# A change to a kernel

A Trainium2 kernel in raw Bass for eight cores. Each change is traced through the code before it is run; then its result is given, and at the end why.

## The inputs

The reference program's inputs, by name, type and shape, before any split over the cores:

~~~text
x: float32 [32, 128, 128]
ctx_1024: float32 [32, 128, 128]
mask_BxSxS2_ik1: int32 [32, 128, 128]
L0_attn_phazor_init_re: float32 [128]
L0_attn_phazor_init_im: float32 [128]
L0_attn_phazor_angle: float32 [128]
L0_attn_ln_minus_ln_phazor_abs: float32 [128]
L0_attn_last_conv_re: float32 [128]
L0_attn_last_conv_im: float32 [128]
L0_attn_ln_phazor_scale: float32 [128]
L0_xattn_Wq: float32 [128, 128]
L0_xattn_bq: float32 [128]
L0_xattn_Wk: float32 [128, 128]
L0_xattn_bk: float32 [128]
L0_xattn_Wv: float32 [128, 128]
L0_xattn_bv: float32 [128]
L0_xattn_Wo: float32 [128, 128]
L0_xattn_bo: float32 [128]
L0_ffn_w_gate: float32 [352, 128]
L0_ffn_w_up: float32 [352, 128]
L0_ffn_w_down: float32 [128, 352]
~~~

## The kernel

This version passes the check below. Parts that the changes do not touch are left out, as marked.

~~~python
from contextlib import ExitStack
import numpy as np
import concourse.bass as bass
from concourse import mybir
F32 = mybir.dt.float32
BF16 = mybir.dt.bfloat16
I32 = mybir.dt.int32
ALU = mybir.AluOpType
ACT = mybir.ActivationFunctionType
AX_X = mybir.AxisListType.X
CORES = 8
P = 128
BATCH = 32
B = BATCH // CORES
S = 128
D = 128
H = 16
DK = D // H
G = 4
NG = H // G
F = 352
NT = -(-F // P)
FT = [(c, min(P, F - c)) for c in range(0, F, P)]
WCOLS = 2 * NT * P + F
BLOCK = 16
NX, NB, NW = D // BLOCK, F // BLOCK, WCOLS // BLOCK
EPS = 1e-5
# ... lines 28 to 33 stand in the diff
TWO_PI = 6.283185307179586
TURN = 6.283185
ROUND = 1.5 * 2.0 ** 23
# ... lines 37 to 39 left out
Q_GATHERS = ((0, 1), (1, 2), (2, B))
# ... lines 41 to 43 left out
STEPS = S + 1
PAR = 7
EARLY = PAR + STEPS + P
LATE = 4 * D + 3 + D + H
def build_decoder(nc, x, early, late, ctx, mask, wf, out):
    with ExitStack() as stack:
        def sb(name, shape, dt=F32):
            return stack.enter_context(nc.sbuf_tensor(name, shape, dt))
        def each(name, shape, dt=F32):
            return [sb(f"{name}{b}", shape, dt) for b in range(B)]
        def sem(name):
            return stack.enter_context(nc.semaphore(name))
        bank = [stack.enter_context(nc.psum_tensor(f"bank{i}", [P, 512], F32)) for i in range(8)]
        X = sb("X", [P, B, D])
        EARLY_SB = sb("EARLY_SB", [P, EARLY])
        LATE_SB = sb("LATE_SB", [P, LATE])
        CTXT = sb("CTXT", [P, B * S])
# ... lines 61 to 64 left out
        IF = EARLY_SB[:, PAR + STEPS:EARLY]
        WT = LATE_SB[:, 0:4 * D].rearrange("p (j d) -> p j d", j=4)
# ... lines 67 to 87 left out
        ST1, ST2, ST3 = (each(f"ST{i}_", [P, 6]) for i in (1, 2, 3))
        MV1, MV2, MV3 = (each(f"MV{i}_", [P, 2]) for i in (1, 2, 3))
        VE1, VE2, VE3 = (each(f"VE{i}_", [P, 1]) for i in (1, 2, 3))
        RS1, RS2, RS3 = (each(f"RS{i}_", [P, 1]) for i in (1, 2, 3))
        XN1 = each("XN1_", [P, D])
        U = each("U", [P, 2, S])
        W = each("W", [P, 2, S])
        M = each("M", [P, 2, S])
        X1 = each("X1_", [P, D])
        X1B = each("X1B", [P, D])
        XN2 = each("XN2_", [P, D])
        XT = each("XT", [P, S])
        QPARTS = sb("QPARTS", [P, 3, B * S], BF16)
        KPARTS = sb("KPARTS", [P, 3, B * S], BF16)
        QS = sb("QS", [P, HL, B * S], BF16)
        KS = sb("KS", [P, HL, B * S], BF16)
        BQK = sb("BQK", [P, 2])
        VZ = sb("VZ", [P, B, H, 32])
        MB = sb("MB", [P, B * S], BF16)
        NM = each("NM", [P, H])
        MS = each("MS", [P, MROWS, H], BF16)
        MT = each("MT", [MROWS * H, S], BF16)
        PT = [[[sb(f"PT{i}_{r}{e}", [P, G * S]) for e in range(2)] for r in range(2)] for i in range(2)]
        OT = each("OT", [P, 2 * S])
        RZ = each("RZ", [P, H])
# ... lines 113 to 119 stand in the diff
        GG = each("GG", [P, F])
        HH = each("HH", [P, F])
        HQ = each("HQ", [P, F])
        HQT = each("HQT", [P, NT, S])
        OUT = each("OUT", [P, D])
        WFQ = sb("WFQ", [P, WCOLS])
        WGU = sb("WGU", [P, 2, F])
        WD = sb("WD", [P, NT, D])
        class Fp4:
            def __init__(self, name, width):
                n = width // BLOCK
                self.n = n
                self.max, self.nudged, self.minus_scale, self.inv = (
                    sb(f"{name}_{part}", [P, n]) for part in ("max", "nudged", "minus_scale", "inv"))
# ... lines 134 to 137 left out
        q_x = [Fp4(f"q_x{b}", D) for b in range(B)]
        q_h = [Fp4(f"q_h{b}", F) for b in range(B)]
# ... lines 140 to 148 left out
        warmed = sem("warmed")
        act_table = sem("act_table")
# ... lines 151 to 157 stand in the diff
        k_done, v_done, q_done = sem("k_done"), sem("v_done"), sem("q_done")
        kp1_ready, kp2_ready, kp3_ready = (sem(f"k{n}_ready") for n in ("p1", "p2", "p3"))
# ... lines 160 to 168 left out
        s_done, max_done, m1_ready, m2_ready = (sem(n) for n in ("s_done", "max_done", "m1_ready", "m2_ready"))
        mT_done, mt_ready = sem("mT_done"), sem("mt_ready")
        st_done, exp_done, pv_done, ot_ready, oT_done = (
            sem(n) for n in ("st_done", "exp_done", "pv_done", "ot_ready", "oT_done"))
        rz_ready, on_ready, onT_done, ont_ready = (sem(n) for n in ("rz_ready", "on_ready", "onT_done", "ont_ready"))
        x2_done, x2_ready = sem("x2_done"), sem("x2_ready")
# ... lines 175 to 187 stand in the diff
        xn1T_ps, x1_ps, xT_ps = bank[5][:, 0:S], bank[6][:, 0:D], bank[7][:, 0:S]
# ... lines 189 to 197 stand in the diff
        def half(e):
            return slice(e * TILE, (e + 1) * TILE)
# ... lines 200 to 205 left out
        def _(sp):
            def load(dst, src, arrived):
                sp.dma_start(dst, src).then_inc(arrived, 16)
            def gather_k(c):
                part = K_PARTS[c]
                sp.wait_ge(ks_clear, 1)
                sp.wait_ge((kp1_ready, kp2_ready, kp3_ready)[part], 1)
                sp.dma_start(KS[c:P:DK, :, :], KPARTS[:, part, :]).then_inc(ks_in, 16)
            def gather_q(n, c):
                part, (first, end) = Q_PARTS[c], Q_GATHERS[n]
                cols = slice(first * S, end * S)
                sp.wait_ge(qs_clear, 1)
# ... lines 218 to 224 stand in the diff
            load(CTXT[:], ctx, ctx_in)
            load(LATE_SB[:], late, late_in)
            load(MI[:], mask, mask_in)
            load(X[:, 2:B, :], x[:, 2:B, :], x_in[2])
# ... lines 229 to 255 left out
            sp.wait_ge(out_stored, 16 * B)
        @block.gpsimd
        def _(pool):
# ... lines 259 to 268 left out
            def carry_decay():
                pool.wait_ge(carry_steps, 2)
                pool.tensor_tensor(carry[:], carry_sum[:], mag[:], ALU.mult).then_inc(carry_ready, 1)
            def bias_o(b):
                pool.wait_ge(x1_ready, b + 1)
                pool.wait_ge(late_in, 16)
                pool.tensor_tensor(X1B[b][:], X1[b][:], BO, ALU.add).then_inc(x1b_ready, 1)
# ... lines 276 to 295 left out
            parts = [(0, NT * P), (NT * P, 2 * NT * P), (2 * NT * P, WCOLS)]
            def weights(j, step):
                c0, c1 = parts[j]
                w, n0, n1 = slice(c0, c1), c0 // BLOCK, c1 // BLOCK
                n = n1 - n0
                if step == 0:
                    pool.wait_ge(w_inv, 1)
                    pool.tensor_tensor(blocks(q_w.norm[:, w]), blocks(WF[:, w]), spread(q_w.inv[:, n0:n1], n),
                                       ALU.mult).then_inc(w_norm, 1)
                elif step == 1:
                    pool.wait_ge(w_magic, j + 1)
                    pool.tensor_tensor(q_w.sum[:, w], q_w.norm[:, w], q_w.magic[:, w], ALU.add).then_inc(w_sum, 1)
                elif step == 2:
                    pool.wait_ge(w_sum, j + 1)
                    pool.tensor_tensor(q_w.grid[:, w], q_w.magic[:, w], q_w.sum[:, w], ALU.subtract)\
                        .then_inc(w_grid, 1)
                else:
                    pool.wait_ge(w_grid, j + 1)
                    pool.wait_ge(w_scale, 1)
# ... lines 315 to 335 stand in the diff
            power1(1)
            clear_v(0)
# ... lines 338 to 379 left out
        def _(act):
# ... lines 381 to 386 left out
            def decay_powers():
                act.wait_ge(decay_steps, 1)
                act.activation(col[:, 2:3], col[:, 1:2], ACT.Exp).then_inc(act_table, 1)
                act.activation(mag[:], steps[:, 1:STEPS], ACT.Exp, scale=col[:, 1:2]).then_inc(act_table, 1)
# ... lines 391 to 396 left out
            def identity():
                act.activation(IB[:], IF, ACT.Identity).then_inc(ib_ready, 1)
            def minus_identity():
                act.activation(minus_IB[:], IF, ACT.Identity, scale=-1.0).then_inc(ni_ready, 1)
            def first_x():
                act.dma_start(X[:, 0:1, :], x[:, 0:1, :]).then_inc(x_in[0], 16)
            def forward_terms():
                act.wait_ge(act_table, 4)
                act.wait_ge(gate_steps, 2)
                act.activation(ab_tmp[:], wave[:, :, 0:S], ACT.Identity, scale=GC[:, 1:2]).then_inc(forward_steps, 1)
# ... lines 407 to 411 left out
            def take_bias():
                act.wait_ge(bias_done, 1)
                act.activation(BQK[:], bias_ps, ACT.Identity).then_inc(bias_ready, 1)
            def keys():
                act.wait_ge(k_done, 1)
                act.wait_ge(bias_ready, 1)
                act.activation(KPARTS[:, 0, :], k_ps, ACT.Identity, bias=bk).then_inc(kp1_ready, 1)
            def values():
# ... lines 420 to 423 left out
                for e in range(2):
                    act.activation(vz[:, :, e, DK * e:DK * (e + 1)], v[:, :, e, :], ACT.Identity).then_inc(v_ready, 1)
            def selector():
                act.wait_ge(late_in, 16)
                act.activation(SEL[:], heads[0:MROWS * H], ACT.Identity).then_inc(sel_ready, 1)
            def keys_second():
                act.wait_ge(k_less, 1)
                act.activation(KPARTS[:, 1, :], k_ps, ACT.Identity, bias=bk).then_inc(kp2_ready, 1)
            def keys_third():
                act.wait_ge(k_less, 2)
                act.activation(KPARTS[:, 2, :], k_ps, ACT.Identity, bias=bk).then_inc(kp3_ready, 1)
            def take_x1(b):
                act.wait_ge(stat2, b + 1)
                act.activation(X1[b][:], x1_ps, ACT.Identity).then_inc(x1_ready, 1)
            def take_xT(b):
                act.wait_ge(xT_done, b + 1)
                act.activation(XT[b][:], xT_ps, ACT.Identity).then_inc(xt_ready, 1)
            def take_q(b):
                act.wait_ge(q_done, b + 1)
                act.activation(QPARTS[:, 0, row(b)], q_ps, ACT.Identity, bias=bq).then_inc(qp1_ready, 1)
            def second_q(b):
                act.wait_ge(q_less, 2 * b + 1)
                act.activation(QPARTS[:, 1, row(b)], q_ps, ACT.Identity, bias=bq).then_inc(qp2_ready, 1)
            def third_q(b):
                act.wait_ge(q_less, 2 * b + 2)
# ... lines 449 to 458 stand in the diff
                act.activation(MT[b][:], mT_ps, ACT.Identity).then_inc(mt_ready, 1)
            def exps(b, r, e):
# ... lines 461 to 463 left out
                act.activation(PT[b % 2][r][e][:], bank[2 + e][:], ACT.Exp, scale=SCALE).then_inc(exp_done, 1)
            def take_o(b):
                act.wait_ge(pv_done, b + 1)
                act.activation(OT[b][:], pv_ps, ACT.Identity).then_inc(ot_ready, 1)
            def take_on(b):
# ... lines 469 to 487 stand in the diff
                act.wait_ge(w_norm, j + 1)
# ... lines 489 to 501 stand in the diff
            decay_powers()
            identity()
# ... lines 504 to 543 left out
            weights_abs(2)
            exps(1, 0, 0)
# ... lines 546 to 551 stand in the diff
            take_o(1)
            exps(2, 0, 0)
            exps(2, 0, 1)
# ... lines 555 to 560 stand in the diff
            take_mT(3)
            take_o(2)
            exps(3, 0, 0)
            exps(3, 0, 1)
            take_on(2)
            absolute_x(1)
            take_xq(0)
# ... lines 568 to 573 stand in the diff
            gate(1)
            absolute_x(2)
            take_on(3)
            absolute_h(0)
            take_x2(3)
            take_xq(2)
# ... lines 580 to 582 left out
            take_out(0)
# ... lines 584 to 588 left out
            take_out(1)
            take_h(2)
# ... lines 591 to 597 stand in the diff
                dve.wait_ge(early_in, 16)
                dve.scalar_tensor_tensor(col[:, 3:4], par[:, 4:5], 1.0 / TWO_PI, par[:, 6:7], ALU.mult, ALU.mult)\
                    .then_inc(turn_steps, 1)
            def whole_turns():
                dve.wait_ge(turn_steps, 1)
                dve.tensor_scalar(col[:, 4:5], col[:, 3:4], ROUND, ROUND, ALU.add, ALU.subtract).then_inc(turn_steps, 1)
            def part_turns():
                dve.wait_ge(turn_steps, 2)
                dve.tensor_tensor(col[:, 5:6], col[:, 3:4], col[:, 4:5], ALU.subtract).then_inc(turn_steps, 1)
            def angles():
                dve.wait_ge(turn_steps, 3)
                dve.tensor_scalar(ang[:, 0, :], steps, col[:, 5:6], 0.25, ALU.mult, ALU.add).then_inc(turn_steps, 1)
                dve.tensor_scalar(ang[:, 1, :], steps, col[:, 5:6], None, ALU.mult).then_inc(turn_steps, 1)
            def whole_angles():
                dve.wait_ge(turn_steps, 5)
                dve.tensor_scalar(rnd[:], ang[:], ROUND, ROUND, ALU.add, ALU.subtract).then_inc(turn_steps, 1)
            def part_angles():
                dve.wait_ge(turn_steps, 6)
                dve.tensor_tensor(ang[:], ang[:], rnd[:], ALU.subtract).then_inc(turn_steps, 1)
# ... lines 617 to 620 left out
            def decays():
                dve.wait_ge(act_table, 2)
                dve.tensor_scalar(DECAY[:], steps[:, 0:S].unsqueeze(1).broadcast_to([P, 2, S]), 1.0, col[:, 2:3],
                                  ALU.min, ALU.mult).then_inc(decay_steps, 1)
            def phazor_gate():
                dve.wait_ge(act_table, 2)
                dve.tensor_scalar(col[:, 6:7], col[:, 2:3], -1.0, 1.0, ALU.mult, ALU.add).then_inc(gate_steps, 1)
            def gate_factors():
                dve.wait_ge(gate_steps, 1)
                dve.tensor_scalar(GC[:], par[:, 0:4], col[:, 6:7], None, ALU.mult).then_inc(gate_steps, 1)
            cos, sin = wave[:, 0, :], wave[:, 1, :]
            def forward_cos():
                dve.wait_ge(forward_steps, 1)
                dve.scalar_tensor_tensor(AB[:, 0, :], cos[:, 0:S], GC[:, 0:1], ab_tmp[:, 1, :],
                                         ALU.mult, ALU.subtract).then_inc(ab_ready, 1)
            def forward_sin():
                dve.wait_ge(forward_steps, 1)
                dve.scalar_tensor_tensor(AB[:, 1, :], sin[:, 0:S], GC[:, 0:1], ab_tmp[:, 0, :],
                                         ALU.mult, ALU.add).then_inc(ab_ready, 1)
            def carry_cos():
                dve.wait_ge(carry_steps, 1)
                dve.scalar_tensor_tensor(carry_sum[:], cos[:, 1:STEPS], GC[:, 2:3], carry_tmp[:],
                                         ALU.mult, ALU.subtract).then_inc(carry_steps, 1)
# ... lines 644 to 646 left out
            def add_eps(b, mv, ve, mv_done, ve_done):
                dve.wait_ge(mv_done, b + 1)
                dve.tensor_scalar(ve[b][:], mv[b][:, 1:2], EPS, None, ALU.add).then_inc(ve_done, 1)
            def stats1(b):
                dve.wait_ge(x_in[min(b, 2)], 16)
                dve.bn_stats(ST1[b][:], X[:, b, :]).then_inc(stat1, 1)
# ... lines 653 to 656 left out
            def stats2(b):
                dve.wait_ge(x1_done, b + 1)
                dve.bn_stats(ST2[b][:], x1_ps).then_inc(stat2, 1)
            def aggregate2(b):
                aggregate(b, ST2, MV2, stat2, mv2)
# ... lines 662 to 669 stand in the diff
                add_eps(b, MV3, VE3, mv3, ve3)
            def norm1(b):
                dve.wait_ge(rs1, b + 1)
                dve.tensor_scalar(XN1[b][:], X[:, b, :], MV1[b][:, 0:1], RS1[b][:], ALU.subtract, ALU.mult)\
                    .then_inc(xn1_ready, 1)
            def turn_back(b):
                dve.wait_ge(xn1T_done, b + 1)
                dve.wait_ge(act_table, 4)
                dve.tensor_tensor(U[b][:], xn1T_ps.unsqueeze(1).broadcast_to([P, 2, S]), wave[:, :, 0:S],
                                  ALU.mult).then_inc(u_ready, 1)
            def scan(b):
                dve.wait_ge(u_ready, b + 1)
                dve.wait_ge(decay_steps, 2)
                dve.tensor_tensor_scan(W[b][:].rearrange("p c s -> p (c s)"), DECAY[:].rearrange("p c s -> p (c s)"),
                                       U[b][:].rearrange("p c s -> p (c s)"), 0.0, ALU.mult, ALU.add)\
                    .then_inc(w_ready, 1)
            def turn_forward(b):
                dve.wait_ge(w_ready, b + 1)
                dve.wait_ge(ab_ready, 2)
                dve.tensor_tensor(M[b][:], W[b][:], AB[:], ALU.mult).then_inc(m_ready, 1)
# ... lines 690 to 699 left out
            def weights_inverse():
                dve.wait_ge(w_nudged, 1)
                dve.reciprocal(q_w.inv[:], q_w.nudged[:]).then_inc(w_inv, 1)
# ... lines 703 to 708 left out
            def maxima(b, r, e):
                dve.wait_ge(s_done, 2 * b + r + 1)
                dve.tensor_reduce(NM[b][:, 2 * G * r + e:2 * G * (r + 1):2],
                                  bank[e][:].rearrange("p (j k) -> p j k", j=G),
                                  AX_X, ALU.max).then_inc(max_done, 1)
            def max_first(b):
                dve.wait_ge(max_done, NG * (b + 1))
                dve.tensor_scalar(MS[b][:, 0, :], NM[b][:], -1.0, None, ALU.mult).then_inc(m1_ready, 1)
            def max_second(b):
                dve.wait_ge(m1_ready, b + 1)
                dve.scalar_tensor_tensor(MS[b][:, 1, :], NM[b][:], -1.0, MS[b][:, 0, :], ALU.mult, ALU.subtract)\
# ... lines 720 to 726 left out
            def normalise(b):
                dve.wait_ge(rz_ready, b + 1)
                dve.tensor_tensor(ON[b][:].rearrange("p (t e d) -> p t e d", e=2, d=DK),
                                  o[:, :, 0:16].rearrange("p t (e d) -> p t e d", e=2),
                                  RZ[b][:].rearrange("p (t e) -> p t e", e=2).unsqueeze(3)
                                  .broadcast_to([P, H // 2, 2, DK]), ALU.mult).then_inc(on_ready, 1)
            def norm2(b):
                dve.wait_ge(rs2, b + 1)
# ... lines 735 to 784 stand in the diff
            exponent()
            part_turns()
# ... lines 787 to 863 left out
            stats3(0)
            aggregate3(0)
            max_first(2)
            max_second(2)
# ... lines 868 to 874 stand in the diff
            maxima(3, 1, 0)
            maxima(3, 1, 1)
            quantise_x(0, 1)
            quantise_x(0, 2)
            quantise_x(0, 3)
            max_first(3)
            max_second(3)
# ... lines 882 to 891 stand in the diff
            quantise_x(1, 1)
            quantise_x(1, 2)
# ... lines 894 to 899 stand in the diff
            eps3(2)
            gated(0)
            hidden(0)
# ... lines 903 to 909 stand in the diff
            quantise_x(2, 2)
            normalise(3)
            quantise_x(2, 3)
            gated(1)
            quantise_x(2, 4)
# ... lines 915 to 928 stand in the diff
            gated(2)
            quantise_x(3, 2)
            hidden(2)
            quantise_x(3, 3)
            quantise_h(2, 0)
# ... lines 934 to 945 stand in the diff
            quantise_h(3, 1)
            quantise_h(3, 2)
# ... lines 948 to 954 stand in the diff
                if when == 'queries turned':
                    pe.wait_ge(xt_ready, b)
                if when == 'weights taken':
                    pe.wait_ge(xt_ready, B)
                    pe.wait_ge(wd_ready, NT)
                if when == 'scores done':
                    pe.wait_ge(exp_done, NG * B)
                spare = bank[7] if when in ('queries turned', 'weights taken') else bank[2]
# ... lines 963 to 965 left out
            def turn_x(b):
# ... lines 967 to 970 left out
                pe.transpose(xn1T_ps, XN1[b][:], IF).then_inc(xn1T_done, 1)
# ... lines 972 to 983 left out
            def turn_x2(b):
# ... lines 985 to 987 left out
                pe.transpose(xT_ps, XN2[b][:], IF).then_inc(xT_done, 1)
            def by_half(dst, w, src):
                for e in range(2):
                    mm = pe.matmul(dst[half(e), :], w[:, e:P:2], src, start=True, stop=True)
                return mm
            def order_bias():
                pe.wait_ge(late_in, 16)
                by_half(bias_ps, IF, LATE_SB[:, 4 * D:4 * D + 2]).then_inc(bias_done, 1)
# ... lines 996 to 1001 left out
            def less_q(b, part):
                pe.wait_ge((qp1_ready, qp2_ready)[part], b + 1)
                pe.matmul(q_ps, minus_IB[:], QPARTS[:, part, row(b)], start=False, stop=True,
                          skip_group_check=True).then_inc(q_less, 1)
            def less_k(part):
                pe.wait_ge((kp1_ready, kp2_ready)[part], 1)
                pe.wait_ge(ni_ready, 1)
                pe.matmul(k_ps, minus_IB[:], KPARTS[:, part, :], start=False, stop=True,
                          skip_group_check=True).then_inc(k_less, 1)
# ... lines 1011 to 1014 left out
            def project_v():
                for b in range(B):
                    mm = pe.matmul(v_ps[:, row(b)], CTXT[:, row(b)], WT[:, 2, :], start=True, stop=True)
                mm.then_inc(v_done, 1)
            def scores(b, r):
# ... lines 1020 to 1037 left out
                for j in range(G):
                    for e in range(2):
                        mm = pe.matmul(bank[e][:, j * S:(j + 1) * S], QS[half(e), G * r + j, row(b)],
# ... lines 1041 to 1050 left out
            def scores_T(b, r):
                n = 2 * b + r
                for e in range(2):
                    if n >= 1:
                        pe.wait_ge(exp_done, 2 * n - 1 + e)
# ... lines 1056 to 1062 left out
            def less_max(b, r):
# ... lines 1064 to 1066 left out
                for e in range(2):
                    for j in range(G):
                        h = 2 * (G * r + j) + e
                        mm = pe.matmul(bank[2 + e][:, j * S:(j + 1) * S],
                                       SEL[:, h:h + 1].broadcast_to([MROWS * H, S]), MT[b][:],
                                       start=False, stop=(j == G - 1), skip_group_check=True)
                mm.then_inc(st_done, 1)
            def weigh_v(b, r):
                pe.wait_ge(exp_done, NG * b + 2 * r + 2)
                if r == 0 and b == 0:
                    pe.wait_ge(qp3_ready, B)
                elif r == 0:
                    pe.wait_ge(x2_ready, b)
                for e in range(2):
                    for t in range(4):
                        h = 8 * r + 2 * t + e
                        mm = pe.matmul(pv_ps[32 * t:32 * (t + 1), r * S:(r + 1) * S], VZ[:, b, h, :],
                                       PT[b % 2][r][e][:, t * S:(t + 1) * S], start=(e == 0), stop=(e == 1),
                                       skip_group_check=True, tile_position=(0, 32 * t))
                if r == 1:
                    mm.then_inc(pv_done, 1)
            def turn_o(b):
                pe.wait_ge(ot_ready, b + 1)
                for r in range(2):
                    mm = pe.transpose(oT_ps[:, r * S:(r + 1) * S], OT[b][:, r * S:(r + 1) * S], IF)
                mm.then_inc(oT_done, 1)
            def turn_on(b):
                pe.wait_ge(on_ready, b + 1)
                pe.transpose(onT_ps, ON[b][:], IF).then_inc(onT_done, 1)
            def project_o(b):
                pe.wait_ge(x1b_ready, b + 1)
                pe.wait_ge(ont_ready, b + 1)
                pe.matmul(x2_ps, IF, X1B[b][:], start=True, stop=False, skip_group_check=True)
                pe.matmul(x2_ps, ONT[b][:], WT[:, 3, :], start=False, stop=True, skip_group_check=True)\
                    .then_inc(x2_done, 1)
            def turn_weights():
                pe.wait_ge(u_ready, B)
# ... lines 1104 to 1147 stand in the diff
            keep_warm(4, 'start')
            turn_x(1)
# ... lines 1150 to 1252 left out
            down(0)
# ... lines 1254 to 1260 left out
            down(1)
            keep_warm(2, 'scores done')
            turn_h(2)
            keep_warm(3, 'scores done')
            down(2)
# ... lines 1266 to 1272 stand in the diff
           L0_ffn_w_gate, L0_ffn_w_up, L0_ffn_w_down):
    import concourse.bacc as bacc
# ... lines 1275 to 1277 left out
    for j, v in enumerate((L0_attn_phazor_init_re, L0_attn_phazor_init_im, L0_attn_last_conv_re,
# ... lines 1279 to 1284 left out
    by_dim = np.arange(D).reshape(H, DK).T.reshape(-1)
    for j, w in enumerate((arr(L0_xattn_Wq)[by_dim], arr(L0_xattn_Wk)[by_dim], L0_xattn_Wv, L0_xattn_Wo)):
        late[:, j * D:(j + 1) * D] = arr(w).T
    late[:, 4 * D] = arr(L0_xattn_bq)[by_dim]
    late[:, 4 * D + 1] = arr(L0_xattn_bk)[by_dim]
    late[:, 4 * D + 2] = arr(L0_xattn_bv)
# ... lines 1291 to 1293 left out
    for side, w in enumerate((L0_ffn_w_gate, L0_ffn_w_up)):
        for j, (c, rows) in enumerate(FT):
            at = (side * NT + j) * P
# ... lines 1297 to 1302 left out
    for c in range(CORES):
        rows = slice(c * B, (c + 1) * B)
# ... lines 1305 to 1316 left out
~~~

## The check

Each version is built for the chip and then run in the instruction-level simulator with its race detector on. The run must end, and the outputs must be finite and agree with the reference within bounds. A version can fail by a data race, a semaphore race, a deadlock, NaN or inf, wrong values, a read of memory that it has not written, or a refusal by the build. The simulator fills memory that was never written with NaN and refuses most reads of bytes that still belong to an earlier tile.

## Change 1, to the kernel above

~~~diff
--- before.py
+++ after.py
@@ -28,6 +28,7 @@
 SCALE = DK ** -0.5
 MASKED = -float(2 ** 60)
 TINY_SCALE = 1e-12
+TURNED = (0, 1, 2)
 TIE_DOWN = 1.0 + 2.0 ** -22
 MAGIC_UNIT = 2.0 ** 22
 LEAST_MAGIC = MAGIC_UNIT * (1.0 + 2.0 ** -7)
@@ -113,7 +114,7 @@
         ON = each("ON", [P, D])
         ONT = each("ONT", [P, S])
         X2 = each("X2_", [P, D])
-        XN3 = each("XN3_", [P, D])
+        XC = each("XC", [P, D])
         XQ = each("XQ", [P, D])
         XQT = each("XQT", [P, S])
         SG = each("SG", [P, F])
@@ -151,7 +152,8 @@
         ab_ready, carry_ready = sem("ab_ready"), sem("carry_ready")
         stat1, mv1, ve1, rs1, xn1_ready = (sem(n) for n in ("stat1", "mv1", "ve1", "rs1", "xn1_ready"))
         stat2, mv2, ve2, rs2, xn2_ready = (sem(n) for n in ("stat2", "mv2", "ve2", "rs2", "xn2_ready"))
-        stat3, mv3, ve3, rs3, xn3_ready = (sem(n) for n in ("stat3", "mv3", "ve3", "rs3", "xn3_ready"))
+        stat3, mv3, ve3, rs3 = (sem(n) for n in ("stat3", "mv3", "ve3", "rs3"))
+        xc_ready = [sem(f"xc_ready{b}") for b in range(B)]
         xn1T_done, u_ready, w_ready, m_ready = (sem(n) for n in ("xn1T_done", "u_ready", "w_ready", "m_ready"))
         x1_done, x1_ready, x1b_ready = sem("x1_done"), sem("x1_ready"), sem("x1b_ready")
         xT_done, xt_ready = sem("xT_done"), sem("xt_ready")
@@ -175,13 +177,16 @@
         w_max, w_nudged, w_scale, w_inv, w_norm, w_abs, w_magic, w_sum, w_grid, wfq_ready = (
             sem(f"w_{n}") for n in ("max", "nudged", "scale", "inv", "norm", "abs", "magic", "sum", "grid", "q_ready"))
         wT_done, wgu_ready, wd_ready = sem("wT_done"), sem("wgu_ready"), sem("wd_ready")
+        x_scaled, h_scaled = ([sem(f"{n}_scaled{b}") for b in range(B)] for n in "xh")
         x_stage = [sem(f"x_stage{b}") for b in range(B)]
         h_stage = [sem(f"h_stage{b}") for b in range(B)]
         xq_ready, hq_ready = ([sem(f"{n}q_ready{b}") for b in range(B)] for n in "xh")
         xqT_done, xqt_ready = sem("xqT_done"), sem("xqt_ready")
+        gate_done = sem("gate_done")
         gu_done, sg_ready, gg_ready, hh_ready = sem("gu_done"), sem("sg_ready"), sem("gg_ready"), sem("hh_ready")
         hT_done, hqt_ready = sem("hT_done"), sem("hqt_ready")
         down_done, out_ready = sem("down_done"), sem("out_ready")
+        last_hqt_ready, last_out_ready = sem("last_hqt_ready"), sem("last_out_ready")
         out_stored = sem("out_stored")
         k_ps, v_ps = bank[0][:], bank[1][:]
         q_ps, bias_ps = bank[4][:, 0:S], bank[4][:, S:S + 2]
@@ -189,9 +194,11 @@
         mT_ps = bank[6][0:MROWS * H, 384:384 + S // 2].bitcast(BF16)
         pv_ps, oT_ps = bank[4][:, 0:2 * S], bank[4][:, 2 * S:4 * S]
         onT_ps, x2_ps = bank[4][:, 0:S], bank[4][:, S:2 * S]
-        gate_ps, xqT_ps = bank[5][:, 0:F], bank[5][:, F:F + S]
-        up_ps = bank[6][:, 0:F]
-        hT_ps, down_ps = bank[7][:, 0:NT * S], bank[7][:, NT * S:NT * S + D]
+        gate_ps, xqT_ps = ([bank[i][:, c] for i in (5, 5, 5, 3)] for c in (slice(0, F), slice(F, F + S)))
+        up_ps = [bank[i][:, 0:F] for i in (6, 6, 6, 1)]
+        hT_ps = [[bank[i][:, c:c + S] for i, c in at] for at in
+                 [((7, 0), (7, S), (7, 2 * S))] * (B - 1) + [((0, 0), (0, S), (1, 0))]]
+        down_ps = [bank[7][:, NT * S:NT * S + D]] * (B - 1) + [bank[6][:, 0:D]]
         def row(b):
             return slice(b * S, (b + 1) * S)
         bq, bk = BQK[:, 0:1], BQK[:, 1:2]
@@ -218,7 +225,10 @@
                 sp.wait_ge((qp1_ready, qp2_ready, qp3_ready)[part], end)
                 sp.dma_start(QS[c:P:DK, :, cols], QPARTS[:, part, cols]).then_inc(qs_in[n], 16)
             def store(b):
-                sp.wait_ge(out_ready, b + 1)
+                if b < B - 1:
+                    sp.wait_ge(out_ready, b + 1)
+                else:
+                    sp.wait_ge(last_out_ready, 1)
                 sp.dma_start(out[b], OUT[b][:]).then_inc(out_stored, 16)
             load(EARLY_SB[:], early, early_in)
             load(X[:, 1:2, :], x[:, 1:2, :], x_in[1])
@@ -315,21 +325,22 @@
                     pool.tensor_tensor(blocks(WFQ[:, w]), blocks(q_w.grid[:, w]), spread(q_w.minus_scale[:, n0:n1], n),
                                        ALU.mult).then_inc(wfq_ready, 1)
             def divide(q, stage, src):
-                pool.wait_ge(stage, 4)
+                pool.wait_ge(stage, 3)
                 pool.tensor_tensor(blocks(q.norm[:]), blocks(src[:]), spread(q.inv[:], q.n), ALU.mult)\
                     .then_inc(stage, 1)
-            def rescale(q, stage, dst, dst_ready):
-                pool.wait_ge(stage, 8)
+            def rescale(q, stage, scaled, dst, dst_ready):
+                pool.wait_ge(stage, 7)
+                pool.wait_ge(scaled, 1)
                 pool.tensor_tensor(blocks(dst[:]), blocks(q.grid[:]), spread(q.minus_scale[:], q.n), ALU.mult)\
                     .then_inc(dst_ready, 1)
             def divide_x(b):
-                divide(q_x[b], x_stage[b], XN3[b])
+                divide(q_x[b], x_stage[b], XC[b])
             def rescale_x(b):
-                rescale(q_x[b], x_stage[b], XQ[b], xq_ready[b])
+                rescale(q_x[b], x_stage[b], x_scaled[b], XQ[b], xq_ready[b])
             def divide_h(b):
                 divide(q_h[b], h_stage[b], HH[b])
             def rescale_h(b):
-                rescale(q_h[b], h_stage[b], HQ[b], hq_ready[b])
+                rescale(q_h[b], h_stage[b], h_scaled[b], HQ[b], hq_ready[b])
             pool.wait_ge(pool_const, 2)
             clear_q()
             power1(0)
@@ -449,10 +460,10 @@
                 act.activation(QPARTS[:, 2, row(b)], q_ps, ACT.Identity, bias=bq).then_inc(qp3_ready, 1)
             def take_weights():
                 act.wait_ge(wT_done, 1)
-                act.activation(WGU[:, 0, :], gate_ps, ACT.Identity).then_inc(wgu_ready, 1)
-                act.activation(WGU[:, 1, :], up_ps, ACT.Identity).then_inc(wgu_ready, 1)
+                act.activation(WGU[:, 0, :], gate_ps[0], ACT.Identity).then_inc(wgu_ready, 1)
+                act.activation(WGU[:, 1, :], up_ps[0], ACT.Identity).then_inc(wgu_ready, 1)
                 for j, (c, rows) in enumerate(FT):
-                    act.activation(WD[0:rows, j, :], hT_ps[0:rows, j * D:(j + 1) * D], ACT.Identity)\
+                    act.activation(WD[0:rows, j, :], hT_ps[0][j][0:rows, :], ACT.Identity)\
                         .then_inc(wd_ready, 1)
             def take_mT(b):
                 act.wait_ge(mT_done, b + 1)
@@ -469,19 +480,24 @@
                 act.wait_ge(onT_done, b + 1)
                 act.activation(ONT[b][:], onT_ps, ACT.Identity, bias=bv).then_inc(ont_ready, 1)
             def take_x2(b):
-                act.wait_ge(x2_done, b + 1)
+                act.wait_ge(stat3, b + 1)
                 act.activation(X2[b][:], x2_ps, ACT.Identity).then_inc(x2_ready, 1)
+            def turned(b):
+                act.wait_ge(mv3, b + 1)
+                act.wait_ge(x2_ready, b + 1)
+                act.activation(XC[b][:], X2[b][:], ACT.Identity, bias=MV3[b][:, 0:1], scale=-1.0)\
+                    .then_inc(xc_ready[b], 1)
             def take_xq(b):
                 act.wait_ge(xqT_done, b + 1)
-                act.activation(XQT[b][:], xqT_ps, ACT.Identity).then_inc(xqt_ready, 1)
+                act.activation(XQT[b][:], xqT_ps[b], ACT.Identity).then_inc(xqt_ready, 1)
             def gate(b):
-                act.wait_ge(gu_done, b + 1)
-                act.activation(SG[b][:], gate_ps, ACT.Tanh, scale=0.5).then_inc(sg_ready, 1)
+                act.wait_ge(gate_done, b + 1)
+                act.activation(SG[b][:], gate_ps[b], ACT.Tanh, scale=0.5).then_inc(sg_ready, 1)
             def absolute_x(b):
-                act.wait_ge(x_stage[b], 5)
+                act.wait_ge(x_stage[b], 4)
                 act.activation(q_x[b].magic[:], q_x[b].norm[:], ACT.Abs, scale=MAGIC_UNIT).then_inc(x_stage[b], 1)
             def absolute_h(b):
-                act.wait_ge(h_stage[b], 5)
+                act.wait_ge(h_stage[b], 4)
                 act.activation(q_h[b].magic[:], q_h[b].norm[:], ACT.Abs, scale=MAGIC_UNIT).then_inc(h_stage[b], 1)
             def weights_abs(j):
                 w = slice(j * NT * P, min((j + 1) * NT * P, WCOLS))
@@ -489,13 +505,15 @@
                 act.activation(q_w.magic[:, w], q_w.norm[:, w], ACT.Abs, scale=MAGIC_UNIT).then_inc(w_abs, 1)
             def take_h(b):
                 act.wait_ge(hT_done, b + 1)
-                act.activation(HQT[b][:, 0:NT - 1, :], hT_ps[:, 0:(NT - 1) * S], ACT.Identity).then_inc(hqt_ready, 1)
+                i = 7 if b < B - 1 else 0
+                act.activation(HQT[b][:, 0:NT - 1, :], bank[i][:, 0:(NT - 1) * S], ACT.Identity).then_inc(hqt_ready, 1)
                 rows = FT[-1][1]
-                act.activation(HQT[b][0:rows, NT - 1, :], hT_ps[0:rows, (NT - 1) * S:NT * S], ACT.Identity)\
-                    .then_inc(hqt_ready, 1)
+                if b < B - 1:
+                    act.activation(HQT[b][0:rows, NT - 1, :], hT_ps[b][NT - 1][0:rows, :], ACT.Identity)\
+                        .then_inc(hqt_ready, 1)
             def take_out(b):
                 act.wait_ge(down_done, b + 1)
-                act.activation(OUT[b][:], down_ps, ACT.Identity).then_inc(out_ready, 1)
+                act.activation(OUT[b][:], down_ps[b], ACT.Identity).then_inc(out_ready, 1)
             first_x()
             preload()
             decay()
@@ -546,6 +564,7 @@
             exps(1, 0, 1)
             take_on(0)
             take_x2(0)
+            turned(0)
             exps(1, 1, 0)
             exps(1, 1, 1)
             take_mT(2)
@@ -555,6 +574,7 @@
             take_on(1)
             exps(2, 1, 0)
             take_x2(1)
+            turned(1)
             exps(2, 1, 1)
             absolute_x(0)
             take_weights()
@@ -568,6 +588,7 @@
             exps(3, 1, 0)
             exps(3, 1, 1)
             take_x2(2)
+            turned(2)
             gate(0)
             take_o(3)
             take_xq(1)
@@ -591,7 +612,6 @@
             absolute_h(3)
             take_out(2)
             take_h(3)
-            take_out(3)
         @block.vector
         def _(dve):
             def turns():
@@ -662,8 +682,8 @@
             def eps2(b):
                 add_eps(b, MV2, VE2, mv2, ve2)
             def stats3(b):
-                dve.wait_ge(x2_ready, b + 1)
-                dve.bn_stats(ST3[b][:], X2[b][:]).then_inc(stat3, 1)
+                dve.wait_ge(x2_done, b + 1)
+                dve.bn_stats(ST3[b][:], x2_ps).then_inc(stat3, 1)
             def aggregate3(b):
                 aggregate(b, ST3, MV3, stat3, mv3)
             def eps3(b):
@@ -735,50 +755,69 @@
                 dve.wait_ge(x1_ready, b + 1)
                 dve.tensor_scalar(XN2[b][:], X1[b][:], MV2[b][:, 0:1], RS2[b][:], ALU.subtract, ALU.mult)\
                     .then_inc(xn2_ready, 1)
-            def norm3(b):
-                dve.wait_ge(rs3, b + 1)
-                dve.tensor_scalar(XN3[b][:], X2[b][:], MV3[b][:, 0:1], RS3[b][:], ALU.subtract, ALU.mult)\
-                    .then_inc(xn3_ready, 1)
-            def quantise(step, q, stage, src, src_ready, b, dst, dst_ready, times=1.0):
+            def centred(b):
+                dve.wait_ge(mv3, b + 1)
+                dve.wait_ge(x2_ready, b + 1)
+                dve.tensor_scalar(XC[b][:], X2[b][:], MV3[b][:, 0:1], None, ALU.subtract).then_inc(xc_ready[b], 1)
+            def quantise(step, q, stage, src, src_ready, scaled, dst, dst_ready, least):
                 if step == 0:
-                    dve.wait_ge(src_ready, b + 1)
+                    dve.wait_ge(*src_ready)
                     dve.tensor_reduce(q.max[:], blocks(src[:]), AX_X, ALU.max, apply_absolute_value=True)\
                         .then_inc(stage, 1)
                 elif step == 1:
                     dve.wait_ge(stage, 1)
-                    dve.tensor_scalar(q.nudged[:], q.max[:], TIE_DOWN / 6.0, times * TINY_SCALE, ALU.mult, ALU.max)\
+                    dve.tensor_scalar(q.nudged[:], q.max[:], TIE_DOWN / 6.0, least, ALU.mult, ALU.max)\
                         .then_inc(stage, 1)
-                    dve.tensor_scalar(q.minus_scale[:], q.max[:], -1.0 / (6.0 * times), -TINY_SCALE,
-                                      ALU.mult, ALU.min).then_inc(stage, 1)
                 elif step == 2:
-                    dve.wait_ge(stage, 3)
+                    dve.wait_ge(stage, 2)
                     dve.reciprocal(q.inv[:], q.nudged[:]).then_inc(stage, 1)
                 elif step == 3:
-                    dve.wait_ge(stage, 4)
+                    dve.wait_ge(stage, 3)
                     dve.tensor_tensor(blocks(q.norm[:]), blocks(src[:]), spread(q.inv[:], q.n), ALU.mult)\
                         .then_inc(stage, 1)
                 elif step == 4:
-                    dve.wait_ge(stage, 6)
+                    dve.wait_ge(stage, 5)
                     dve.scalar_tensor_tensor(q.sum[:], q.magic[:], LEAST_MAGIC, q.norm[:], ALU.max, ALU.add)\
                         .then_inc(stage, 1)
                 elif step == 5:
-                    dve.wait_ge(stage, 7)
+                    dve.wait_ge(stage, 6)
                     dve.scalar_tensor_tensor(q.grid[:], q.magic[:], LEAST_MAGIC, q.sum[:], ALU.max, ALU.subtract)\
                         .then_inc(stage, 1)
                 else:
-                    dve.wait_ge(stage, 8)
+                    dve.wait_ge(stage, 7)
+                    dve.wait_ge(scaled, 1)
                     dve.tensor_tensor(blocks(dst[:]), blocks(q.grid[:]), spread(q.minus_scale[:], q.n), ALU.mult)\
                         .then_inc(dst_ready, 1)
             def quantise_x(b, step):
-                quantise(step, q_x[b], x_stage[b], XN3[b], xn3_ready, b, XQ[b], xq_ready[b])
+                quantise(step, q_x[b], x_stage[b], XC[b], (xc_ready[b], 1), x_scaled[b], XQ[b], xq_ready[b],
+                         TINY_SCALE * EPS ** 0.5)
+            def scale_x(b):
+                dve.wait_ge(x_stage[b], 1)
+                dve.wait_ge(rs3, b + 1)
+                dve.tensor_scalar(q_x[b].minus_scale[:], q_x[b].max[:], RS3[b][:],
+                                  1.0 / 6.0 if b in TURNED else -1.0 / 6.0, ALU.mult, ALU.mult).then_inc(x_scaled[b], 1)
             def gated(b):
                 dve.wait_ge(sg_ready, b + 1)
-                dve.scalar_tensor_tensor(GG[b][:], SG[b][:], 1.0, gate_ps, ALU.add, ALU.mult).then_inc(gg_ready, 1)
+                dve.scalar_tensor_tensor(GG[b][:], SG[b][:], 1.0, gate_ps[b], ALU.add, ALU.mult).then_inc(gg_ready, 1)
             def hidden(b):
                 dve.wait_ge(gg_ready, b + 1)
-                dve.tensor_tensor(HH[b][:], GG[b][:], up_ps, ALU.mult).then_inc(hh_ready, 1)
+                dve.wait_ge(gu_done, b + 1)
+                dve.tensor_tensor(HH[b][:], GG[b][:], up_ps[b], ALU.mult).then_inc(hh_ready, 1)
             def quantise_h(b, step):
-                quantise(step, q_h[b], h_stage[b], HH[b], hh_ready, b, HQ[b], hq_ready[b], 2.0)
+                quantise(step, q_h[b], h_stage[b], HH[b], (hh_ready, b + 1), h_scaled[b], HQ[b], hq_ready[b],
+                         2.0 * TINY_SCALE)
+            def scale_h(b):
+                dve.wait_ge(h_stage[b], 1)
+                dve.tensor_scalar(q_h[b].minus_scale[:], q_h[b].max[:], -1.0 / 12.0, -TINY_SCALE, ALU.mult, ALU.min)\
+                    .then_inc(h_scaled[b], 1)
+            def take_last_h():
+                dve.wait_ge(hT_done, B)
+                rows = FT[-1][1]
+                dve.tensor_copy(HQT[B - 1][0:rows, NT - 1, :], hT_ps[B - 1][NT - 1][0:rows, :])\
+                    .then_inc(last_hqt_ready, 1)
+            def last_out():
+                dve.wait_ge(down_done, B)
+                dve.tensor_tensor(OUT[B - 1][:], down_ps[B - 1], X2[B - 1][:], ALU.add).then_inc(last_out_ready, 1)
             clear_k()
             turns()
             whole_turns()
@@ -868,7 +907,6 @@
             eps3(0)
             maxima(3, 0, 0)
             maxima(3, 0, 1)
-            norm3(0)
             invert_sums(1)
             normalise(1)
             quantise_x(0, 0)
@@ -882,10 +920,10 @@
             quantise_x(0, 4)
             stats3(1)
             quantise_x(0, 5)
+            scale_x(0)
             quantise_x(0, 6)
             aggregate3(1)
             eps3(1)
-            norm3(1)
             invert_sums(2)
             normalise(2)
             quantise_x(1, 0)
@@ -894,6 +932,7 @@
             quantise_x(1, 3)
             quantise_x(1, 4)
             quantise_x(1, 5)
+            scale_x(1)
             quantise_x(1, 6)
             stats3(2)
             aggregate3(2)
@@ -903,7 +942,6 @@
             quantise_h(0, 0)
             invert_sums(3)
             quantise_h(0, 1)
-            norm3(2)
             quantise_h(0, 2)
             quantise_x(2, 0)
             quantise_x(2, 1)
@@ -915,14 +953,16 @@
             hidden(1)
             quantise_x(2, 5)
             quantise_h(0, 4)
+            scale_x(2)
             quantise_x(2, 6)
+            scale_h(0)
             quantise_h(0, 5)
             stats3(3)
             aggregate3(3)
             eps3(3)
             quantise_h(1, 0)
             quantise_h(1, 1)
-            norm3(3)
+            centred(3)
             quantise_h(1, 2)
             quantise_x(3, 0)
             quantise_x(3, 1)
@@ -934,12 +974,15 @@
             quantise_x(3, 4)
             quantise_x(3, 5)
             quantise_h(2, 1)
+            scale_x(3)
             quantise_x(3, 6)
             quantise_h(1, 4)
             quantise_h(2, 2)
+            scale_h(1)
             quantise_h(1, 5)
             gated(3)
             quantise_h(2, 4)
+            scale_h(2)
             quantise_h(2, 5)
             hidden(3)
             quantise_h(3, 0)
@@ -948,7 +991,10 @@
             quantise_h(3, 3)
             quantise_h(3, 4)
             quantise_h(3, 5)
+            scale_h(3)
             quantise_h(3, 6)
+            take_last_h()
+            last_out()
         @block.tensor
         def _(pe):
             def keep_warm(n, when, b=0):
@@ -1104,44 +1150,62 @@
                 pe.wait_ge(x1_ready, B)
                 pe.wait_ge(xt_ready, B)
                 pe.wait_ge(wfq_ready, 3)
-                for side, dst in enumerate((gate_ps, up_ps)):
+                for side, dst in enumerate((gate_ps[0], up_ps[0])):
                     for j, (c, rows) in enumerate(FT):
                         at = (side * NT + j) * P
                         pe.transpose(dst[:, c:c + rows], WFQ[0:rows, at:at + P], IF[0:rows, 0:rows])
                 for j, (c, rows) in enumerate(FT):
                     at = 2 * NT * P + c
-                    mm = pe.transpose(hT_ps[0:rows, j * D:(j + 1) * D], WFQ[:, at:at + rows], IF)
+                    mm = pe.transpose(hT_ps[0][j][0:rows, :], WFQ[:, at:at + rows], IF)
                 mm.then_inc(wT_done, 1)
             def turn_xq(b):
                 pe.wait_ge(xq_ready[b], 1)
                 if b == 0:
                     pe.wait_ge(wgu_ready, 1)
+                elif b < B - 1:
+                    pe.wait_ge(gg_ready, b)
                 else:
-                    pe.wait_ge(gg_ready, b)
-                pe.transpose(xqT_ps, XQ[b][:], IF).then_inc(xqT_done, 1)
+                    pe.wait_ge(exp_done, NG * B)
+                pe.transpose(xqT_ps[b], XQ[b][:], IF).then_inc(xqT_done, 1)
             def gate_up(b):
                 pe.wait_ge(xqt_ready, b + 1)
                 pe.wait_ge(wgu_ready, 2)
-                if b >= 1:
+                if b == B - 1:
+                    pe.wait_ge(max_done, NG * B)
+                elif b >= 1:
                     pe.wait_ge(hh_ready, b)
-                pe.matmul(gate_ps, XQT[b][:], WGU[:, 0, :], start=True, stop=True)
-                pe.matmul(up_ps, XQT[b][:], WGU[:, 1, :], start=True, stop=True).then_inc(gu_done, 1)
+                pe.matmul(gate_ps[b], XQT[b][:], WGU[:, 0, :], start=True, stop=True).then_inc(gate_done, 1)
+                pe.matmul(up_ps[b], XQT[b][:], WGU[:, 1, :], start=True, stop=True).then_inc(gu_done, 1)
             def turn_h(b):
                 pe.wait_ge(hq_ready[b], 1)
                 if b == 0:
                     pe.wait_ge(wd_ready, NT)
+                elif b < B - 1:
+                    pe.wait_ge(out_ready, b)
                 else:
-                    pe.wait_ge(out_ready, b)
+                    pe.wait_ge(max_done, NG * B)
                 for j, (c, rows) in enumerate(FT):
-                    mm = pe.transpose(hT_ps[0:rows, j * S:(j + 1) * S], HQ[b][:, c:c + rows], IF)
+                    mm = pe.transpose(hT_ps[b][j][0:rows, :], HQ[b][:, c:c + rows], IF)
                 mm.then_inc(hT_done, 1)
             def down(b):
                 pe.wait_ge(hqt_ready, 2 * (b + 1))
                 pe.wait_ge(x2_ready, b + 1)
-                pe.matmul(down_ps, IF, X2[b][:], start=True, stop=False, skip_group_check=True)
+                pe.matmul(down_ps[b], IF, X2[b][:], start=True, stop=False, skip_group_check=True)
                 for j, (c, rows) in enumerate(FT):
-                    mm = pe.matmul(down_ps, HQT[b][0:rows, j, :], WD[0:rows, j, :], start=False, stop=(j == NT - 1),
-                                   skip_group_check=True)
+                    mm = pe.matmul(down_ps[b], HQT[b][0:rows, j, :], WD[0:rows, j, :], start=False,
+                                   stop=(j == NT - 1), skip_group_check=True)
+                mm.then_inc(down_done, 1)
+            def last_down():
+                b = B - 1
+                pe.wait_ge(hh_ready, b)
+                for j in (2, 0, 1):
+                    rows = FT[j][1]
+                    if j == 2:
+                        pe.wait_ge(last_hqt_ready, 1)
+                    else:
+                        pe.wait_ge(hqt_ready, 2 * b + 1)
+                    mm = pe.matmul(down_ps[b], HQT[b][0:rows, j, :], WD[0:rows, j, :], start=(j == 2),
+                                   stop=(j == 1), skip_group_check=True)
                 mm.then_inc(down_done, 1)
             keep_warm(13, 'start')
             turn_x(0)
@@ -1266,7 +1330,7 @@
             keep_warm(5, 'scores done')
             turn_h(3)
             keep_warm(3, 'scores done')
-            down(3)
+            last_down()
 def kernel(x, ctx_1024, mask_BxSxS2_ik1, L0_attn_phazor_init_re, L0_attn_phazor_init_im, L0_attn_phazor_angle,
            L0_attn_ln_minus_ln_phazor_abs, L0_attn_last_conv_re, L0_attn_last_conv_im, L0_attn_ln_phazor_scale,
            L0_xattn_Wq, L0_xattn_bq, L0_xattn_Wk, L0_xattn_bk, L0_xattn_Wv, L0_xattn_bv, L0_xattn_Wo, L0_xattn_bo,
~~~

### Trace

1. The diff in order:
 - `TURNED = (0, 1, 2)` is added, and `XN3` becomes `XC`.
 - Semaphores: `xn3_ready` goes. `xc_ready[b]`, `x_scaled`, `h_scaled`, `gate_done`, `last_hqt_ready` and `last_out_ready` come.
 - PSUM views become per batch: gate/xqT in bank 5, batch 3 in bank 3; up in bank 6, batch 3 in bank 1; hT in bank 7, batch 3 in banks 0 and 1; down in bank 7, batch 3 in bank 6.
 - `store(3)` waits on `last_out_ready`.
 - Pool `divide` waits for stage 3, `rescale` for stage 7 plus `scaled`.
 - ACT: `take_x2` waits on `stat3`; `turned(0..2)` is new; `gate` waits on `gate_done`; `absolute_*` waits for 4; `take_h(3)` does one copy; `take_out(3)` goes.
 - DVE: `stats3` reads `x2_ps` after `x2_done`; `norm3` gives way to `centred(3)`; `quantise` is renumbered; `scale_x`, `scale_h`, `take_last_h` and `last_out` are new.
 - PE: `turn_weights`, `turn_xq`, `gate_up`, `turn_h` and `down` index by batch; `last_down` replaces `down(3)`.

2. Stage counts of `quantise`. Before, step 1 incremented twice, giving 1, 3, 4, 5, then Abs to 6. Now step 0 brings `x_stage[b]` to 1, step 1 to 2, step 2 (waits 2) to 3, step 3 (waits 3) to 4, `absolute_x` (waits 4) to 5, step 4 (waits 5) to 6, step 5 (waits 6) to 7, and step 6 waits 7. `divide` waits 3 and makes 4, matching step 3. The numbers agree. The moved `minus_scale` write is covered by `scaled` at step 6.

3. Algebra of the sign. `turned` forms `-X2 + mean`, the negative of the centred value. `minus_scale` for `TURNED` is `+max * RS3 / 6`. The grid is magic minus sum, so negative norm: `-(−xc/..)·(+scale)` gives `+xc` scaled by RS3. For b = 3, `centred` with `-1.0 / 6.0` gives the same sign. `inv` comes from the centred max, and RS3 factors out. Signs are consistent.

4. Last batch down projection. `down_ps[3]` is bank 6 columns 0:D, and `last_down` begins with `start=(j == 2)`, later ones `start=False`. X2 is added in `last_out`, an operation with one PSUM input and one SBUF input, which VectorE allows. Could the start matmul overwrite `up_ps[2]` while `hidden(2)` reads it? `pe.wait_ge(hh_ready, b)` with b = 3 closes that. `take_last_h` reads bank 1 while `take_h(3)` reads bank 0, so the two engines are in different banks.

5. Batch 3 gate and up. `turn_xq(3)` waits `exp_done` 16 before writing bank 3, and `gate_up(3)` waits `max_done` 16 before writing bank 1. The 'scores done' warm-up goes to `bank[2]`. `turn_h(3)` writes bank 1 only after `hq_ready[3]`, which follows `hidden(3)`, the last reader of `up_ps[3]`.

6. Bank 4 now has DVE reading `x2_ps`. `stats3(b)` waits `x2_done`, and `take_x2(b)` waits `stat3 >= b + 1`. So the ACT read follows the DVE read, and `weigh_v(b + 1, 0)` waits for `x2_ready`. No collision follows. The same line, however, makes ACT depend on DVE's position in its queue, which needs the two orders compared.

7. Batch 0. ACT `take_x2(0)` waits `stat3 >= 1`. DVE issues `stats3(0)`, `aggregate3(0)` before `max_first(2)` and before every `quantise_x`. `turned(0)` waits `mv3 >= 1`, from `aggregate3(0)`. The printed lines give no return path here: `quantise_x(0, 0)`, which waits for `xc_ready[0]`, comes later on DVE.

8. Batch 1. The ACT order in the hunk is `take_on(1)`, `exps(2, 1, 0)`, `take_x2(1)`, `turned(1)`, `exps(2, 1, 1)`, `absolute_x(0)`. `take_x2(1)` begins with `act.wait_ge(stat3, b + 1)`, so 2. The second increment of `stat3` is in `stats3(1)` on DVE. The DVE order is `quantise_x(0, 4)`, `stats3(1)`, `quantise_x(0, 5)`, `scale_x(0)`, `quantise_x(0, 6)`, `aggregate3(1)`. What does `quantise_x(0, 4)` need? `dve.wait_ge(stage, 5)` on `x_stage[0]`. Steps 0 to 3 of batch 0, all printed on DVE, reach 4. The fifth comes from `absolute_x(0)` on ACT, which stands behind `take_x2(1)`.

9. Can another instruction supply either count? `x_stage[0]`: the old code waited for 6 at step 4, reached by 1 + 2 + 1 + 1 on DVE and 1 by Abs, so a Pool `divide_x(0)` is not part of batch 0. No later step helps, since they are behind step 4. `stat3`: only `stats3` increments it, and batch 0 supplies one. The Trainium skill (the PSUM page) says ScalarE and VectorE queues are strict FIFO, so neither engine can pass its waiting entry. The old `take_x2(1)` waited only for `x2_done`, from PE, and could go on to `absolute_x(0)`; the changed line closes the loop.

10. A second edge in the same place: `turned(1)` waits `mv3 >= 2`, from `aggregate3(1)`, which lies behind `quantise_x(0, 6)`. That needs grid stages that also need `absolute_x(0)`. So even without the `stat3` edge the cycle exists.

11. Batches 2 and 3 for comparison. `stats3(2)` follows `quantise_x(1, 6)`, which needs `absolute_x(1)`; ACT issues that before `take_x2(2)`. `stats3(3)` follows `quantise_h(0, 4)` and `quantise_x(2, 5)`, needing `absolute_h(0)` and `absolute_x(2)`, both before ACT's `take_x2(3)`. Those orders close; only batch 1 does not.

12. Weighing: no bank, sign or stage fault appears in the printed lines. The cycle ACT `take_x2(1)` → DVE `stats3(1)` → DVE `quantise_x(0, 4)` → ACT `absolute_x(0)` → behind `take_x2(1)` is met on every schedule. The forecast is that ACT and DVE stall for ever there, with `stat3` at 1 and `x_stage[0]` at 4, before any output is stored.

Verdict before the run: it deadlocks (chance of passing: 3 in 100).

### Result

The version deadlocked.

~~~text
DeadlockException: Deadlock detected!
simulate(): machine quiescent with 47 timeline(s) still parked — deadlock:
  core 0 I-126: parked on SemWait { wait: SyncWait { sync_type: semaphore, id: 237, ant_name: Some("out_ready"), wait_mode: sem_ge_imm, wait_value: Some(1), wait_reg: None }, receive_overhead_ns: 0 }
  core 0 I-1304: parked on SemWait { wait: SyncWait { sync_type: semaphore, id: 189, ant_name: Some("x2_ready"), wait_mode: sem_ge_imm, wait_value: Some(2), wait_reg: None }, receive_overhead_ns: 29 }
  core 0 I-220: parked on SemWait { wait: SyncWait { sync_type: semaphore, id: 136, ant_name: Some("ve3"), wait_mode: sem_ge_imm, wait_value: Some(2), wait_reg: None }, receive_overhead_ns: 35 }
[cut]
~~~

## Trying a fix

Steps 8 and 10 found both cycles. The message, cut before ACT and DVE, parks waits for `x2_ready` 2 (likely `weigh_v(2, 0)`) and `ve3` 2, from `eps3(1)`. Batch 1's copy must not await `stats3(1)`; `turned(1)` must follow `absolute_x(0)`. Moving the copy could delay PE's scores.

~~~diff
--- before.py
+++ after.py
@@ -481,5 +481,5 @@
                 act.activation(ONT[b][:], onT_ps, ACT.Identity, bias=bv).then_inc(ont_ready, 1)
             def take_x2(b):
-                act.wait_ge(stat3, b + 1)
+                act.wait_ge(x2_done if b == 1 else stat3, b + 1)
                 act.activation(X2[b][:], x2_ps, ACT.Identity).then_inc(x2_ready, 1)
             def turned(b):
@@ -575,7 +575,7 @@
             exps(2, 1, 0)
             take_x2(1)
-            turned(1)
             exps(2, 1, 1)
             absolute_x(0)
+            turned(1)
             take_weights()
             take_mT(3)
@@ -683,6 +683,6 @@
                 add_eps(b, MV2, VE2, mv2, ve2)
             def stats3(b):
-                dve.wait_ge(x2_done, b + 1)
-                dve.bn_stats(ST3[b][:], x2_ps).then_inc(stat3, 1)
+                dve.wait_ge(x2_ready if b == 1 else x2_done, b + 1)
+                dve.bn_stats(ST3[b][:], X2[b][:] if b == 1 else x2_ps).then_inc(stat3, 1)
             def aggregate3(b):
                 aggregate(b, ST3, MV3, stat3, mv3)
~~~

ACT reaches `absolute_x(0)` as before change 1. DVE then runs through `aggregate3(1)`, which releases `turned(1)`. Batch 1's statistics read `X2[1]` after `x2_ready` 2, so bank 4 may be rewritten safely; other batches keep the PSUM read. Every count stays the same. The remaining risk is a hidden order, race or wrong value in batches 2 and 3, batch 3's new PSUM banks not having run yet; the printed waits make that unlikely. Chance of passing: 85 in 100.

The patched version passed the check.

The run confirms that the patched version ends with correct values; it was not run on a chip. The patch cures both cycles, but batch 1 gives up the change's direct PSUM read; none of its three hunks was tested alone. "must not await `stats3(1)`" is too strong: `stats3(1)` ahead of `quantise_x(0, 4)` would break that edge too. "`turned(1)` must follow `absolute_x(0)`" is too strong in the same way: with `aggregate3(1)` also ahead of `quantise_x(0, 4)`, that wait would close no cycle. The remark on PE's scores guesses at left-out lines.

## Why change 1 failed

The rule is the Trainium skill's (the PSUM page): ScalarE and VectorE queues are strict FIFO. Before the change, `take_x2(1)` waited for `x2_done` from the PE, so it did not need VectorE to pass `quantise_x(0, 4)`. A chip would hang too (not run): the skill's page on debugging hangs lists unsatisfiable semaphore waits as a cause.

The trace in hindsight. The forecast was right, by the true cause. Steps 8 and 9 decided it, and their counts hold. Step 10's second edge, through `mv3`, is real, and the patched version moves `turned(1)` behind `absolute_x(0)` to remove it. Step 11's clearance of batches 2 and 3 holds: the patched version leaves their waits and their places in both queues as they were, and it passed. That run also supports the sign, bank and stage counts of steps 2 to 5; of step 6 it supports the PSUM read for batches 0, 2 and 3 alone, since batch 1 now reads `X2[1]`. The two queue orders and the waits that decide it are printed. That no left-out line adds to `stat3` or `x_stage[0]`, and that `aggregate3` raises `mv3`, rests on left-out lines, the body of `aggregate` among them.

To carry over. When a copy on one in-order engine is made to wait for a statistic from another engine, list what each engine issues ahead of both instructions and check that neither list needs, directly or through a third engine, something queued behind the other's wait, for every batch separately.
